# A change to a kernel

A Trainium2 kernel in raw Bass. Each change is traced through the code before it is run; then its result is given, and at the end why.

## The inputs

The reference program's inputs, by name, type and shape:

~~~text
x: float32 [16, 512, 128]
adj: int32 [16, 512, 512]
L0_gnn_W: float32 [128, 128]
L0_gnn_a_1: float32 [128, 1]
L0_gnn_a_2: float32 [128, 1]
L0_gnn_a_12: float32 [128, 128]
L0_gnn_W_1: float32 [128, 128]
L0_gnn_W_2: float32 [128, 128]
L0_ffn_gate_w: float32 [128, 16]
L0_ffn_gate_b: float32 [16]
L0_ffn_w1: float32 [16, 128, 256]
L0_ffn_b1: float32 [16, 256]
L0_ffn_w2: float32 [16, 256, 128]
L0_ffn_b2: float32 [16, 128]
L0_ffn_gamma: float32 [128]
L0_ffn_beta: float32 [128]
~~~

## The kernel

This version passes the check below. Parts that the changes do not touch are left out, as marked.

~~~python
from contextlib import ExitStack
import concourse.bass as bass
from concourse import mybir
F32 = mybir.dt.float32
BF16 = mybir.dt.bfloat16
I32 = mybir.dt.int32
U32 = mybir.dt.uint32
ALU = mybir.AluOpType
ACT = mybir.ActivationFunctionType
AX_X = mybir.AxisListType.X
P = 128
ALPHA = 0.2
NEG_INF = -9e15
EPS = 1e-5
def graph_attention_and_routed_experts(nc, x, adj, W, a_1, a_2, a_12, W_1, W_2, gate_w, gate_b, w1, b1, w2, b2,
                                       gamma, beta, out):
    G, N, D = x.shape
    TPG = N // P
    TILES = G * TPG
    TOK = G * N
    E, _, F = w1.shape
    FC = F // P
    K = 2
    assert D == P and N == 512 and FC == 2 and E == 16
    META = 1
    ROW = D + META
    TU = 16
    XS = 28
    YS = 16
    CH = 16
    BT = 4
    WS = 12
    NB = 8
    GROUPS = ((0, 10), (10, G))
    FULL = [(g1 - g0) * N * K // P for g0, g1 in GROUPS]
    REAL = [f + E - 1 for f in FULL]
    NT = sum(REAL)
    PLACES = [f + E for f in FULL]
    XT = sum(PLACES)
    SQ = 32
    XC = [-(-p // SQ) for p in PLACES]
    assert XT % TU == 0 and PLACES[0] % TU == 0
    TURNS = XT // TU
    BATCHES = -(-NT // BT)
    PER = 8
    SG = 3
    SD = 23
    YB = 6
    AB = 2
    VB = 4
    RB = 4
    PARTS = 3
    LAST_PARTS = ((0, 2), (2, 4))
    BURST = 4
    bins = [nc.dram_tensor(f"expert_bins_{u}", (sum(PLACES[:u + 1]) * P, ROW), F32, kind="Internal").ap()
            for u in range(2)]
    results = nc.dram_tensor("expert_results", (XT * P, D), F32, kind="Internal").ap()
    bias_parts = nc.dram_tensor("bias_parts", (PARTS, E, D), BF16, kind="Internal").ap()
    with ExitStack() as ctx:
        def sb(name, shape, dt=F32):
            return ctx.enter_context(nc.sbuf_tensor(name, shape, dt))
        def sem(name):
            return ctx.enter_context(nc.semaphore(name))
        bank = [ctx.enter_context(nc.psum_tensor(f"bank{i}", [P, 512], F32)) for i in range(8)]
        ident = sb("ident", [P, P])
        ident_bf = sb("ident_bf", [P, P], BF16)
        ones_bf = sb("ones_bf", [P, P], BF16)
        before_bf = sb("before_bf", [P, P], BF16)
        expert_no = sb("expert_no", [P, E])
        tile_row = sb("tile_row", [P, XT // SQ + 2])
        ones = sb("ones", [P, P])
        half = sb("half", [P, 2 * TPG])
        W_sb = sb("W_sb", [P, D])
        a12_sb = sb("a12_sb", [P, D])
        a1_sb = sb("a1_sb", [P, 1])
        a2_sb = sb("a2_sb", [P, 1])
        WT = sb("WT", [P, D])
        a12T = sb("a12T", [P, D])
        C_sb = sb("C_sb", [P, D])
        M_sb = sb("M_sb", [P, D])
        u1 = sb("u1", [P, 1])
        u2 = sb("u2", [P, 1])
        M_rows = sb("M_rows", [P, 2])
        W21 = sb("W21", [P, 2 * D])
        gate_sb = sb("gate_sb", [P, E])
        gate_bias = sb("gate_bias", [P, E])
        w2_sb = sb("w2_sb", [P, E * FC * D])
        b1_rows = sb("b1_rows", [E * FC, P])
        b1_cols = sb("b1_cols", [P, E * FC])
        b2_rows = sb("b2_rows", [E, D])
        b2_rest = sb("b2_rest", [E, 2, D])
        b2_part = sb("b2_part", [E, PARTS, D], BF16)
        b2_sum = sb("b2_sum", [PARTS * 32, E * D], BF16)
        gamma_all = sb("gamma_all", [P, D])
        beta_all = sb("beta_all", [P, D])
        x_sb = sb("x_sb", [P, TILES, D])
        row_min = sb("row_min", [P, TPG])
        row_sum = sb("row_sum", [P, TILES])
        gap = sb("gap", [P, TPG])
        gate_tanh = sb("gate_tanh", [P, TPG])
        with ExitStack() as graph_only:
            adj_sb = graph_only.enter_context(nc.sbuf_tensor("adj_sb", [P, TPG, N], I32))
            no_edge = graph_only.enter_context(nc.sbuf_tensor("no_edge", [P, TPG, N], BF16))
            relu4 = graph_only.enter_context(nc.sbuf_tensor("relu4", [P, 2, N], F32))
            prob = graph_only.enter_context(nc.sbuf_tensor("prob", [P, TPG, N], F32))
            vh = graph_only.enter_context(nc.sbuf_tensor("vh", [P, 2, TPG, 2 * D], F32))
            z = graph_only.enter_context(nc.sbuf_tensor("z", [P, TPG, D], F32))
            z_exp = graph_only.enter_context(nc.sbuf_tensor("z_exp", [P, TPG, D], F32))
        y = sb("y", [P, YS, D])
        yy = sb("yy", [P, YB, TPG, K * D])
        acc = sb("acc", [P, AB, TPG * D])
        feat = sb("feat", [P, TPG, D])
        featT = sb("featT", [P, 2, N])
        qT = sb("qT", [P, 2, N])
        probT = sb("probT", [P, TPG, N])
        rinv = sb("rinv", [P, TPG])
        bn = sb("bn", [P, 2 * TPG, 6])
        mv = sb("mv", [P, 2 * TPG, 2])
        var_eps = sb("var_eps", [P, 2 * TPG])
        rstd = sb("rstd", [P, 2 * TPG])
        feat_shift = sb("feat_shift", [P, TPG])
        row_out = sb("row_out", [P, RB, K, TPG, ROW])
        slots = sb("slots", [P, G, TPG, K], U32)
        x2T = sb("x2T", [P, N])
        logit = sb("logit", [P, TPG, E])
        top = sb("top", [P, TPG, 8])
        top_no = sb("top_no", [P, TPG, 8], U32)
        onehot = sb("onehot", [P, TPG * K, E])
        member = sb("member", [P, TPG, E], BF16)
        over = sb("over", [P, G + 1, E])
        tail_end = sb("tail_end", [P, G + 1, E])
        seg_end = sb("seg_end", [P, G, E])
        zeros = sb("zeros", [P, E])
        over_new = sb("over_new", [P, E])
        grown_up = sb("grown_up", [P, E], I32)
        grown = sb("grown", [P, E], I32)
        past_old = sb("past_old", [P, E])
        jump = sb("jump", [P, E])
        new_end = sb("new_end", [P, E])
        from_new = sb("from_new", [P, TPG, E])
        place = sb("place", [P, TPG, E])
        jumped = sb("jumped", [P, TPG, E])
        picked = sb("picked", [P, TPG * K, E])
        passed = [sb(f"passed{u}", [SQ, XC[u], (GROUPS[u][1] - GROUPS[u][0]) * E]) for u in range(2)]
        segment = [sb(f"segment{u}", [SQ, XC[u], SQ]) for u in range(2)]
        segment_row = [sb(f"segment_row{u}", [SQ, XC[u] * SQ]) for u in range(2)]
        segment_i = sb("segment_i", [1, XT], I32)
        expert_i = sb("expert_i", [1, XT], I32)
        xg = sb("xg", [P, XS, ROW])
        xgT = sb("xgT", [P, NB, P])
        w1_cur = sb("w1_cur", [P, WS, F])
        w1_all = sb("w1_all", [P, E, F])
        hidT = sb("hidT", [P, NB, F])
        final_mv = sb("final_mv", [P, VB, TPG, 2])
        final_var = sb("final_var", [P, VB, TPG])
        final_rstd = sb("final_rstd", [P, VB, TPG])
        final_root = sb("final_root", [P, VB, TPG])
        final_half = sb("final_half", [P, VB, TPG])
        s_early, s_gnn_w, s_late, s_const = sem("early_made"), sem("gnn_weights_loaded"), sem("late_loaded"), sem("constants_made")
        s_first_w, s_gate_w = sem("first_weights_loaded"), sem("gate_weights_loaded")
        s_M, s_u1, s_W21 = sem("query_weights_made"), sem("query_bias_steps"), sem("product_weights_centred")
        s_b1, s_b1_cols = sem("b1_transposed"), sem("b1_cols_copied")
        s_wt, s_wt_sb = sem("setup_matmul_done"), sem("setup_copied")
        s_x, s_adj = [sem(f"x_loaded_{u}") for u in range(3)], sem("adj_loaded")
        s_mask = sem("mask_made")
        s_bn, s_bn1, s_bn2 = sem("first_stats_made"), sem("feat_stats_made"), sem("row_stats_made")
        s_mv1, s_mv2 = sem("feat_variances_made"), sem("row_variances_made")
        s_rs1, s_rs2 = sem("feat_rstd_made"), sem("row_rstd_made")
        s_row_out, s_row_kept, s_slots = sem("row_out_copied"), sem("row_kept"), sem("slot_steps")
        s_pow = [sem("feat_rstd_step"), sem("row_rstd_step")]
        s_feat, s_x2n = sem("feat_made"), sem("rows_made")
        s_ft, s_ft_sb = sem("featT_done"), sem("featT_copied")
        s_qt, s_qt_sb = sem("qT_done"), sem("qT_copied")
        s_logit, s_fshift = sem("logits_done"), sem("feat_shift_made")
        s_hv, s_hv_sb = sem("vh_done"), sem("vh_copied")
        s_s, s_relu, s_em, s_exp = sem("scores_done"), sem("relu_made"), sem("masked_logits_made"), sem("prob_made")
        s_pt, s_pte, s_pto = sem("probT_done"), sem("probT_even_copied"), sem("probT_odd_copied")
        s_pv, s_z, s_e = sem("pv_done"), sem("z_made"), sem("elu_exp_made")
        s_zs, s_rinv = sem("z_steps"), sem("row_sums_inverted")
        s_x2t, s_x2t_sb = sem("x2T_done"), sem("x2T_copied")
        s_gate = sem("gate_steps")
        s_member, s_rank, s_slot = sem("member_made"), sem("rank_done"), sem("slots_made")
        s_bin = [sem(f"rows_in_bins_{r}") for r in range(RB)]
        s_tab, s_tab_done = sem("table_steps"), sem("table_made")
        s_blank, s_blank_bins = sem("blank_rows_made"), [[sem(f"bins_blanked_{u}_{c}") for c in range(PLACES[u] // CH)] for u in range(2)]
        s_blank_results = sem("unused_place_blanked")
        s_xg = [sem(f"tokens_loaded_{u}") for u in range(XS // BT)]
        s_tx, s_xgt = sem("xgT_done"), sem("xgT_copied")
        s_mm1, s_hr = sem("hidden_done"), sem("hidden_relu_made")
        s_w1 = sem("expert_w1_copied")
        s_mm2, s_y = sem("expert_out_done"), sem("expert_out_made")
        s_st = [sem(f"results_stored_{u}") for u in range(SG)]
        s_place = sem("places_made")
        s_gap, s_gtanh = sem("gap_made"), sem("gate_tanh_made")
        s_yy = [sem(f"results_loaded_{u}") for u in range(YB)]
        s_fvar = sem("final_var_made")
        s_sum, s_fs, s_beta = sem("tokens_summed"), sem("final_stats"), sem("beta_added")
        s_centred, s_fmv, s_frs, s_fo = sem("final_centred"), sem("final_mean_var"), sem("final_rstd"), sem("final_made")
        s_root, s_newton = sem("final_root_made"), sem("final_rstd_steps")
        s_out = sem("out_stored")
        s_b2, s_cut, s_parts = sem("b2_loaded"), sem("b2_cut_steps"), sem("b2_parts_stored")
        s_cleared, s_b2_sum = sem("b2_sum_cleared"), sem("b2_parts_loaded")
        s_yy_late, s_half_out = sem("late_results_loaded"), sem("last_half_made")
        s_settled = {name: sem(f"waited_{name}") for name in ("Pool", "DVE")}
        def wait_for(eng, s, value):
            if not isinstance(value, int) or value > 0:
                eng.wait_ge(s, value)
        def settle(eng):
            eng.sem_inc(s_settled[eng.engine.name], 1)
        def tiles_of(array, k):
            return array[:, k * TPG:(k + 1) * TPG] if isinstance(k, int) else array[:, bass.ds(k * TPG, TPG)]
        def xg_of(k):
            return x_sb[:, k * TPG:(k + 1) * TPG, :] if isinstance(k, int) else x_sb[:, bass.ds(k * TPG, TPG), :]
        def tile_at(array, k, i):
            t = k * TPG + i
            return array[:, bass.ds(t, 1)] if not isinstance(t, int) else array[:, t:t + 1]
        class Steps:
            def __init__(self, eng, s, turn, each, done=0):
                self.eng, self.s, self.turn, self.each, self.n = eng, s, turn, each, done
            def did(self, ins):
                ins.then_inc(self.s, 1)
                self.n += 1
            def wait(self):
                self.eng.wait_ge(self.s, self.turn * self.each + self.n)
            def end(self):
                assert self.n == self.each, (self.n, self.each)
        def turns(body, after=3):
            for k in range(-2, G + after):
                body(k, k % 2, k // 2)
        def has(k, back):
            return not isinstance(k, int) or 0 <= k - back < G
        named = [0]
        def int_registers(eng, table, at, n, high):
            named[0] += 1
            regs = [eng.alloc_register(f"{table.name}_{named[0]}_{i}") for i in range(n)]
            eng.reg_load(regs, table[0:1, bass.ds(at, n)] if not isinstance(at, int) else table[0:1, at:at + n])
            out = [nc.s_assert_within(eng.snap(r), 0, high, skip_runtime_bounds_check_because="made from counts")
                   for r in regs]
            return out, regs
        class TileNumbers:
            def __init__(self, eng, table, high):
                self.eng, self.table, self.high = eng, table, high
                self.held = {}
            def fetch(self, k):
                if k >= TURNS or k in self.held:
                    return
                old = self.held.pop(k - 2, None)
                if old is not None:
                    for r in old[1]:
                        self.eng.free_register(r)
                self.held[k] = int_registers(self.eng, self.table, k * TU, TU, self.high)
            def of(self, t):
                self.fetch(t // TU)
                return self.held[t // TU][0][t % TU]
            def ahead(self, t):
                if t % TU == TU // 2:
                    self.fetch(t // TU + 1)
        LAG = 3
        def pos(t):
            return t if t < REAL[0] else t - REAL[0] + PLACES[0]
        STATS = {g: 46 + 10 * g for g in range(G - 2)}
        CENTRE = {g: n + 1 for g, n in STATS.items()}
        FINAL = {g: n + 5 for g, n in STATS.items()}
        ROOT = {g: n + 7 for g, n in STATS.items()}
        STORE = {g: n + 28 for g, n in STATS.items()}
        def graph_at(t, where):
            found = [g for g, n in where.items() if n == t]
            return found[0] if found else None
        def begun(where, end):
            return sum(n < end for n in where.values())
        def group_of(t):
            u = 0 if t < REAL[0] else 1
            return (t - REAL[0] * u + 1) // PER + u * (REAL[0] // PER + 1)
        def last_tile(g):
            u = 0 if g < GROUPS[0][1] else 1
            return min(8 * (g - GROUPS[u][0] + 1) + E - 1, REAL[u]) - 1 + REAL[0] * u
        def tiles_for_gather(g, n):
            paced = last_tile(0) + 1 + (g * TPG * K + n) // BURST * (BURST + 1)
            return min(max(last_tile(g) + 1, paced), NT)
        def last_group(g):
            return group_of(last_tile(g))
        def chunks_used(u, g):
            def upto(n):
                return -(-min(8 * n + E - 1, REAL[u]) // CH) if n else 0
            n = g - GROUPS[u][0]
            return range(upto(n), upto(n + 1))
        TOKEN_BANKS, HIDDEN_BANKS, OUT_BANKS = (4, 5), (0, 1, 2, 3), (6, 7)
        ONE_OUT = 5
        def batch(b):
            return range(BT * b, min(BT * b + BT, NT))
        def loads(b):
            u = REAL[0]
            parts = (range(BT * b, min(BT * b + BT, u)), range(max(BT * b, u), batch(b)[-1] + 1))
            return [r for r in parts if len(r)]
        def loaded(eng, b):
            ring = XS // BT
            eng.wait_ge(s_xg[b % ring], 16 * sum(len(loads(c)) for c in range(b % ring, b + 1, ring)))
        def y_slot(t):
            return (pos(t) + 1) % YS
        def slot_user(t):
            return max((o for o in range(t) if pos(o) <= pos(t) - YS), default=-1)
        def stored_as(t):
            f = 0 if t < REAL[0] else REAL[0]
            return range(t, min(t + 2, f + REAL[f > 0])) if (t - f) % 2 else range(f, f + 1) if t == f else None
        def stored(eng, q):
            done = [t for t in range(NT) if stored_as(t) and group_of(t) <= q and group_of(t) % SG == q % SG]
            eng.wait_ge(s_st[q % SG], 16 * len(done))
        def pairs(b):
            return range(2 * b, 2 * b + len(batch(b)) // 2)
        def tokens_bank(b):
            return TOKEN_BANKS[b % 2]
        def hidden_bank(p):
            return HIDDEN_BANKS[p % 4]
        def out_bank(b):
            return OUT_BANKS[0] if b < ONE_OUT else OUT_BANKS[(b - ONE_OUT + 1) % 2]
        def out_user(b):
            return b - 1 if b < ONE_OUT else -1 if b == ONE_OUT else b - 2
        def xT_of(t):
            return bank[tokens_bank(t // BT)][:, t % BT * P:(t % BT + 1) * P]
        def hidden_of(t, c):
            o = t % 2 * F + c * P
            return bank[hidden_bank(t // 2)][:, o:o + P]
        def out_psum(t):
            return bank[out_bank(t // BT)][:, t % BT * D:(t % BT + 1) * D]
        def sums_of(g):
            return acc[:, g % AB, :]
        LATE = 5
        SPLIT_AT = 9
        CUTS = 5
        GATE_STEPS, SLOT_STEPS = 3, 6
        def bin_wait(eng, g):
            if g >= 0:
                eng.wait_ge(s_bin[g % RB], 16 * K * TPG * (g // RB + 1))
        block = ctx.enter_context(nc.Block())
        @block.sync
        def _(sp):
            x_v = x.rearrange("g (i p) d -> g p i d", p=P)
            adj_v = adj.rearrange("g (i p) j -> g p i j", p=P)
            def bcast(v, n):
                return v.rearrange("(a n) -> a n", a=1).to_broadcast((P, n))
            def load_x(g):
                sp.dma_start(xg_of(g), x_v[g]).then_inc(s_x[g % 3], 16)
            def load_adj(g):
                wait_for(sp, s_mask, g)
                sp.dma_start(adj_sb[:, :, :], adj_v[g]).then_inc(s_adj, 16)
            def blank(u, c):
                at = (c * CH + (PLACES[0] if u else 0)) * P
                sp.dma_start(bins[u][at:at + CH * P, :].rearrange("(p t) r -> p t r", p=P),
                             xg[:, 0:CH, :]).then_inc(s_blank_bins[u][c], 16)
            load_x(0)
            sp.dma_start(a2_sb[:, :], a_2).then_inc(s_first_w, 16)
            sp.dma_start(a1_sb[:, :], a_1).then_inc(s_first_w, 16)
            load_adj(0)
            load_x(1)
            sp.dma_start(gate_sb[:, :], gate_w).then_inc(s_gate_w, 16)
            sp.dma_start(gate_bias[:, :], bcast(gate_b, E)).then_inc(s_gate_w, 16)
            load_x(2)
            sp.wait_ge(s_blank, 1)
            blank(0, 0)
            sp.dma_start(results[REAL[0] * P:PLACES[0] * P, :], xg[:, 0, 0:D]).then_inc(s_blank_results, 16)
            for g in range(1, G):
                load_adj(g)
                if g in (1, 3, 5, 7, 9):
                    blank(0, (g + 1) // 2)
                if g in (10, 11, 13, 15):
                    blank(1, (g - 9) // 2 if g > 10 else 0)
                if g + 2 < G:
                    load_x(g + 2)
                if g == 2:
                    sp.dma_start(b1_rows[:, :], b1.rearrange("e (c p) -> (e c) p", p=P)).then_inc(s_late, 16)
                    sp.dma_start(gamma_all[:, :], bcast(gamma, D)).then_inc(s_late, 16)
                    sp.dma_start(beta_all[:, :], bcast(beta, D)).then_inc(s_late, 16)
                if g == 4:
                    sp.dma_start(w2_sb[:, :].rearrange("p (a d) -> p a d", d=D),
                                 w2.rearrange("e (c p) d -> p (e c) d", p=P)).then_inc(s_late, 16)
                if g == 4:
                    sp.dma_start(b2_rows[:, :], b2).then_inc(s_b2, 16)
                if g == 6:
                    sp.dma_start(w1_all[:, :, :], w1.rearrange("e p f -> p e f")).then_inc(s_late, 16)
                if g == SPLIT_AT + 2:
                    sp.wait_ge(s_cut, CUTS)
                    sp.dma_start(bias_parts.rearrange("j e d -> e j d"), b2_part[:, :, :]).then_inc(s_parts, 16)
                if g == SPLIT_AT + 3:
                    sp.wait_ge(s_parts, 16)
                    sp.wait_ge(s_cleared, 1)
                    for j in range(PARTS):
                        sp.dma_start(b2_sum[32 * j:32 * j + 1, :],
                                     bias_parts[j:j + 1].rearrange("j e d -> j (e d)")).then_inc(s_b2_sum, 16)
            out_v = out.rearrange("g (i p) d -> g p i d", p=P)
            def store(g):
                sp.wait_ge(s_fo, g + 1)
                sp.dma_start(out_v[g], xg_of(g)).then_inc(s_out, 16)
            def load_tokens(b):
                for r in loads(b):
                    u = 0 if r[0] < REAL[0] else 1
                    if r[0] in (0, REAL[0]):
                        for g in range(GROUPS[u][1] - RB, GROUPS[u][1]):
                            bin_wait(sp, g)
                    wait_for(sp, s_y, r[-1] - XS + 1)
                    v = r[0] % XS
                    sp.dma_start(xg[:, v:v + len(r), :],
                                 bins[u][pos(r[0]) * P:(pos(r[-1]) + 1) * P, :].rearrange("(t p) r -> p t r", p=P)).then_inc(
                        s_xg[r[0] // BT % (XS // BT)], 16)
            def store_results(t):
                r = stored_as(t)
                if r:
                    sp.wait_ge(s_y, r[-1] + 1)
                    v = y_slot(t)
                    sp.dma_start(results[pos(t) * P:(pos(r[-1]) + 1) * P, :].rearrange("(t p) d -> p t d", p=P),
                                 y[:, v:v + len(r), :]).then_inc(s_st[group_of(t) % SG], 16)
            for n in range(NT + SD):
                if n < NT and n % BT == 0:
                    load_tokens(n // BT)
                if n >= SD:
                    store_results(n - SD)
                if graph_at(n, STORE) is not None:
                    store(graph_at(n, STORE))
            for g in range(begun(STORE, NT + SD), G - 1):
                store(g)
            for c, (i0, i1) in enumerate(LAST_PARTS):
                sp.wait_ge(s_half_out, c + 1)
                sp.dma_start(out_v[G - 1][:, i0:i1, :], xg_of(G - 1)[:, i0:i1, :]).then_inc(s_out, 16)
            sp.wait_ge(s_out, 16 * (G + 1))
        @block.gpsimd
        def _(pool):
            nc.gpsimd.memset(ident[:, :], 0.0)
            nc.gpsimd.memset(before_bf[:, :], 1.0)
            nc.gpsimd.memset(ones_bf[:, :], 1.0)
            nc.gpsimd.memset(ones[:, :], 1.0)
            nc.gpsimd.memset(half[:, :], -0.5).then_inc(s_early, 1)
            pool.wait_ge(s_early, 1)
            nc.gpsimd.affine_select(ident[:, :], ident[:, :], [[-1, P]], ALU.not_equal, 1.0, base=0,
                                    channel_multiplier=1)
            nc.gpsimd.affine_select(before_bf[:, :], before_bf[:, :], [[1, P]], ALU.is_gt, 0.0, base=0,
                                    channel_multiplier=-1).then_inc(s_early, 1)
            pool.wait_ge(s_early, 2)
            nc.gpsimd.tensor_copy(ident_bf[:, :], ident[:, :])
            nc.gpsimd.iota(expert_no[:, :], [[1, E]], base=0, channel_multiplier=0,
                           allow_small_or_imprecise_dtypes=True)
            for u in range(2):
                at = XC[0] * u
                last = nc.gpsimd.iota(tile_row[:, at:at + XC[u]], [[P * SQ, XC[u]]], base=u * PLACES[0] * P,
                                      channel_multiplier=P, allow_small_or_imprecise_dtypes=True)
            last.then_inc(s_const, 1)
            def rstds(o, n, made, done):
                pool.wait_ge(made, n)
                settle(pool)
                nc.gpsimd.tensor_scalar(var_eps[:, o:o + TPG], mv[:, o:o + TPG, 1:2].rearrange("p a b -> p (a b)"), EPS,
                                        None, ALU.add).then_inc(s_pow[o // TPG], 1)
                pool.wait_ge(s_pow[o // TPG], n)
                if o == 0:
                    wait_for(pool, s_feat, n - 1)
                nc.gpsimd.tensor_tensor(rstd[:, o:o + TPG], var_eps[:, o:o + TPG], half[:, o:o + TPG],
                                        ALU.pow).then_inc(done, 1)
            def scatter_row(g, i, j):
                r = g % RB
                u = 0 if g < GROUPS[0][1] else 1
                if i == 0 and j == 0:
                    for c in chunks_used(u, g):
                        pool.wait_ge(s_blank_bins[u][c], 16)
                nc.gpsimd.indirect_dma_start(bins[u], bass.IndirectOffsetOnAxis(ap=slots[:, g, i, j:j + 1], axis=0),
                                             row_out[:, r, j, i, :], None).then_inc(s_bin[r], 16)
            def after_masked(k, i):
                if has(k, 0):
                    pool.wait_ge(s_em, k * TPG + i + 1)
            def after_prob(k, n):
                if has(k, 0):
                    pool.wait_ge(s_exp, k * TPG + n)
            def body(k, b, h):
                if k == 1:
                    nc.gpsimd.memset(b2_sum[:, :], 0.0).then_inc(s_cleared, 1)
                if k == G + 1:
                    rstds(TPG, k - 1, s_mv2, s_rs2)
                if has(k, 4):
                    pool.wait_ge(s_slot, k - 3)
                    pool.wait_ge(s_row_out, k - 3)
                    settle(pool)
                    scatter_row(k - 4, 0, 0)
                    after_masked(k, 0)
                    scatter_row(k - 4, 0, 1)
                    after_prob(k, 1)
                    scatter_row(k - 4, 1, 0)
                    after_masked(k, 1)
                    scatter_row(k - 4, 1, 1)
                if has(k, -2):
                    rstds(0, k + 3, s_mv1, s_rs1)
                if has(k, 4):
                    scatter_row(k - 4, 2, 0)
                if has(k, 2) and k <= G:
                    rstds(TPG, k - 1, s_mv2, s_rs2)
                if has(k, 4):
                    after_masked(k, 2)
                    scatter_row(k - 4, 2, 1)
                    after_masked(k, 3)
                    scatter_row(k - 4, 3, 0)
                    after_prob(k, 3)
                    scatter_row(k - 4, 3, 1)
            turns(body, 4)
            def gather_results(g):
                b, q = g % YB, last_group(g)
                for old in range(last_group(g - 1) + 1 if g else 0, q + 1):
                    stored(pool, old)
                wait_for(pool, s_sum, g - YB + 1)
                rows = (pos(max(t for t in range(NT) if group_of(t) == q)) + 1) * P
                for i in range(TPG):
                    for j in range(K):
                        pool.wait_ge(s_y, tiles_for_gather(g, i * K + j))
                        done = s_yy_late if g == G - 1 and i >= LAST_PARTS[1][0] else s_yy[b]
                        nc.gpsimd.indirect_dma_start(yy[:, b, i, j * D:(j + 1) * D], None, results[0:rows, :],
                                                     bass.IndirectOffsetOnAxis(ap=slots[:, g, i, j:j + 1],
                                                                               axis=0)).then_inc(done, 16)
            pool.wait_ge(s_blank_results, 16)
            for g in range(G):
                gather_results(g)
        @block.scalar
        def _(act):
            act.dma_start(W_sb[:, :], W).then_inc(s_first_w, 16)
            act.dma_start(a12_sb[:, :], a_12).then_inc(s_first_w, 16)
            act.preload_act_table(ACT.Exp)
            act.dma_start(W21[:, 0:D], W_2).then_inc(s_gnn_w, 16)
            act.dma_start(W21[:, D:2 * D], W_1).then_inc(s_gnn_w, 16)
            def copied(ins):
                ins.then_inc(s_wt_sb, 1)
            act.wait_ge(s_wt, 1)
            copied(nc.scalar.copy(WT[:, :], bank[0][:, 0:P]))
            copied(nc.scalar.copy(a12T[:, :], bank[0][:, P:2 * P]))
            act.wait_ge(s_wt, 2)
            copied(nc.scalar.copy(C_sb[:, :], bank[1][:, 0:D]))
            copied(nc.scalar.copy(u1[:, :], bank[1][:, D:D + 1]))
            copied(nc.scalar.copy(u2[:, :], bank[1][:, D + 1:D + 2]))
            def pt_copy(g, i):
                n = g * TPG + i
                act.wait_ge(s_pt, n + 1)
                wait_for(act, s_pv, n + 1 - TPG)
                nc.scalar.copy(probT[:, i, :], bank[2 + i % 2][:, :]).then_inc(s_pto if i % 2 else s_pte, 1)
            def relu(k, i):
                act.wait_ge(s_s, k * TPG + i + 1)
                nc.scalar.activation(relu4[:, i % 2, :], bank[i % 2][:, :], ACT.Relu, scale=4.0).then_inc(s_relu, 1)
            def exps(k, i):
                act.wait_ge(s_em, k * TPG + i + 1)
                nc.scalar.activation(prob[:, i, :], prob[:, i, :], ACT.Exp, bias=row_min[:, i:i + 1], scale=-1.0,
                                     accum_out=tile_at(row_sum, k, i)).then_inc(s_exp, 1)
            def elu_exp(g):
                act.wait_ge(s_z, g + 1)
                nc.scalar.activation(z_exp[:, :, :], z[:, :, :], ACT.Exp).then_inc(s_e, 1)
            def rows_copy(g):
                act.wait_ge(s_x2t, g + 1)
                nc.scalar.copy(x2T[:, :], bank[7][:, :]).then_inc(s_x2t_sb, 1)
            def products_copy(k, b):
                for pair in range(2):
                    act.wait_ge(s_hv, 2 * k + pair + 1)
                    if pair == 0:
                        wait_for(act, s_z, k - 1)
                    nc.scalar.copy(vh[:, b, 2 * pair:2 * pair + 2, :].rearrange("p a b -> p (a b)"),
                                   bank[4 + pair][:, :]).then_inc(s_hv_sb, 1)
            def features_copy(g, b):
                act.wait_ge(s_ft, g + 1)
                nc.scalar.activation(featT[:, b, :], bank[4][:, :], ACT.Identity, bias=ones[:, 0:1]).then_inc(s_ft_sb, 1)
            def queries_copy(g, b):
                act.wait_ge(s_qt, g + 1)
                if g == 0:
                    act.wait_ge(s_u1, 2)
                nc.scalar.activation(qT[:, b, :], bank[5][:, :], ACT.Identity, bias=u1[:, :]).then_inc(s_qt_sb, 1)
            def rows_out(g):
                act.wait_ge(s_x2n, g + 1)
                nc.scalar.copy(row_out[:, g % RB, 1, :, 0:D], row_out[:, g % RB, 0, :, 0:D]).then_inc(s_row_out, 1)
            def features(g):
                act.wait_ge(s_fshift, g + 1)
                wait_for(act, s_ft, g)
                for c in range(TPG):
                    last = nc.scalar.activation(feat[:, c, :], x_sb[:, g * TPG + c, :], ACT.Identity,
                                                bias=feat_shift[:, c:c + 1], scale=rstd[:, c:c + 1])
                last.then_inc(s_feat, 1)
            def gate_weights(g):
                act.wait_ge(s_gap, g + 1)
                nc.scalar.activation(gate_tanh[:, :], gap[:, :], ACT.Tanh, scale=-0.5).then_inc(s_gtanh, 1)
                act.wait_ge(s_gtanh, g + 1)
                for j in range(K):
                    nc.scalar.activation(row_out[:, g % RB, j, :, D:D + 1].rearrange("p a b -> p (a b)"), gate_tanh[:, :],
                                         ACT.Identity, bias=ones[:, 0:1], scale=1.0 - 2.0 * j)
            def body(k, b, h):
                if has(k, 0):
                    relu(k, 0)
                if has(k, 1):
                    pt_copy(k - 1, 0)
                if has(k, 0):
                    relu(k, 1)
                    exps(k, 0)
                if has(k, 3):
                    rows_copy(k - 3)
                if has(k, 1):
                    pt_copy(k - 1, 1)
                if has(k, 0):
                    products_copy(k, b)
                if has(k, 1):
                    pt_copy(k - 1, 2)
                    pt_copy(k - 1, 3)
                if has(k, 2):
                    elu_exp(k - 2)
                if has(k, 0):
                    exps(k, 1)
                    relu(k, 2)
                if has(k, -1):
                    features_copy(k + 1, 1 - b)
                if has(k, 3):
                    gate_weights(k - 3)
                    rows_out(k - 3)
# ... lines 608 to 619 left out
            def tokens_copy(b):
                act.wait_ge(s_tx, b + 1)
                wait_for(act, s_mm1, 2 * b - 2)
                n, o = len(batch(b)), BT * b % NB
                nc.scalar.copy(xgT[:, o:o + n, :].rearrange("p a d -> p (a d)"),
                               bank[tokens_bank(b)][:, 0:n * P]).then_inc(s_xgt, 1)
            def hidden_relu(p):
                act.wait_ge(s_mm1, p + 1)
                wait_for(act, s_mm2, p // 2 - 1)
                for t in (2 * p, 2 * p + 1):
                    e = experts.of(pos(t))
                    for c in range(FC):
                        r = nc.scalar.activation(hidT[:, t % NB, c * P:(c + 1) * P], hidden_of(t, c), ACT.Relu,
                                                 bias=b1_cols[:, bass.ds(e * FC + c, 1)])
                r.then_inc(s_hr, 1)
                for t in (2 * p, 2 * p + 1):
                    experts.ahead(pos(t))
            def final_root_of(g):
                act.wait_ge(s_fvar, g + 1)
                nc.scalar.activation(final_root[:, g % VB, :], final_var[:, g % VB, :], ACT.Sqrt).then_inc(s_root, 1)
# ... lines 640 to 656 left out
            for b in range(1, BATCHES):
# ... lines 658 to 672 left out
                for t in batch(b):
                    if graph_at(t, ROOT) is not None:
                        final_root_of(graph_at(t, ROOT))
            for g in range(begun(ROOT, NT), G - 1):
                final_root_of(g)
            for c, (i0, i1) in enumerate(LAST_PARTS):
# ... lines 679 to 682 left out
        def _(pe):
            mm = nc.tensor.matmul
            def keep_warm(n):
                for _ in range(n):
                    mm(bank[7][:, 0:P], ident[:, :], ident[:, :], start=True, stop=True)
# ... lines 688 to 702 left out
            def prob_transposes(g, i):
                pe.wait_ge(s_exp, g * TPG + i + 1)
                wait_for(pe, s_pto if i % 2 else s_pte, g * 2 + i // 2)
                for c in range(TPG):
                    last = nc.tensor.transpose(bank[2 + i % 2][:, c * P:(c + 1) * P], prob[:, i, c * P:(c + 1) * P],
                                               ident[:, :])
                last.then_inc(s_pt, 1)
            def scores(k, b, i):
                if i == 0:
                    pe.wait_ge(s_mask, k + 1)
                    pe.wait_ge(s_qt_sb, k + 1)
                wait_for(pe, s_em, k * TPG + i - 1)
                mm(bank[i % 2][:, :], ident_bf[:, :], no_edge[:, i, :], start=True, stop=False)
                mm(bank[i % 2][:, :], qT[:, b, i * P:(i + 1) * P], featT[:, b, :], start=False, stop=True).then_inc(s_s, 1)
            def values(g, b, i):
                if i == 0:
                    wait_for(pe, s_z, g)
                    pe.wait_ge(s_hv_sb, 2 * g + 2)
                pe.wait_ge(s_pto if i % 2 else s_pte, g * 2 + i // 2 + 1)
                for c in range(TPG):
                    last = mm(bank[6][:, i * P:(i + 1) * P], probT[:, i, c * P:(c + 1) * P], vh[:, b, c, 0:D],
                              start=(c == 0), stop=(c == TPG - 1))
                last.then_inc(s_pv, 1)
            def ranks(g):
                pe.wait_ge(s_member, g + 1)
                for a in range(TPG + 1):
                    o = bank[7][:, E * (a + 1):E * (a + 2)]
                    for c in range(a):
                        last = mm(o, ones_bf[:, :], member[:, c, :], start=(c == 0), stop=(a == TPG and c == a - 1))
                    if a < TPG:
                        last = mm(o, before_bf[:, :], member[:, a, :], start=(a == 0), stop=True)
                last.then_inc(s_rank, 1)
            def features_products(k, b):
                pe.wait_ge(s_ft_sb, k + 1)
                pe.wait_ge(s_qt_sb, k + 1)
                if k == 0:
                    pe.wait_ge(s_W21, 1)
                for i in range(TPG):
                    last = mm(bank[4 + i // 2][:, (i % 2) * 2 * D:(i % 2 + 1) * 2 * D],
                              featT[:, b, i * P:(i + 1) * P], W21[:, :], start=True, stop=True)
                    if i % 2:
                        last.then_inc(s_hv, 1)
            def rows_transposes(g):
                pe.wait_ge(s_x2n, g + 1)
                wait_for(pe, s_slot, g)
                for c in range(TPG):
                    last = nc.tensor.transpose(bank[7][:, c * P:(c + 1) * P], row_out[:, g % RB, 0, c, 0:D], ident[:, :])
                last.then_inc(s_x2t, 1)
            def logits(g):
                pe.wait_ge(s_x2t_sb, g + 1)
                if g == 0:
                    pe.wait_ge(s_gate_w, 16 * 2)
                for c in range(TPG):
                    last = mm(bank[7][:, E * (c + 1):E * (c + 2)], x2T[:, c * P:(c + 1) * P], gate_sb[:, :],
                              start=True, stop=True)
                last.then_inc(s_logit, 1)
            def features_transposes(g):
                pe.wait_ge(s_feat, g + 1)
                wait_for(pe, s_hv_sb, 2 * g - 1)
                for i in range(TPG):
                    last = nc.tensor.transpose(bank[4][:, i * P:(i + 1) * P], feat[:, i, :], ident[:, :])
                last.then_inc(s_ft, 1)
            def queries(g, b):
                pe.wait_ge(s_ft_sb, g + 1)
                wait_for(pe, s_hv_sb, 2 * g)
                mm(bank[5][:, :], M_sb[:, :], featT[:, b, :], start=True, stop=True).then_inc(s_qt, 1)
            def query_sums():
                pe.wait_ge(s_M, 3)
                mm(bank[0][:, 0:1], M_sb[:, :], ones[:, 0:1], start=True, stop=True).then_inc(s_wt, 1)
# ... lines 772 to 821 left out
            def tokens_transposes(b):
                if b < 2:
                    pe.wait_ge(*graph_reads[tokens_bank(b)])
                wait_for(pe, s_xgt, b - 1)
                loaded(pe, b)
                for t in batch(b):
                    last = nc.tensor.transpose(xT_of(t), xg[:, t % XS, 0:D], ident[:, :])
                last.then_inc(s_tx, 1)
            def first(b):
                pe.wait_ge(s_xgt, b + 1)
                for p in pairs(b):
                    if p < 4:
                        pe.wait_ge(*graph_reads[hidden_bank(p)])
                    wait_for(pe, s_hr, p - 3)
                    pe.wait_ge(s_w1, 2 * p + 2)
                    for t in (2 * p, 2 * p + 1):
                        for c in range(FC):
                            m1 = mm(hidden_of(t, c), w1_cur[:, t % WS, c * P:(c + 1) * P], xgT[:, t % NB, :], start=True,
                                    stop=True)
                    m1.then_inc(s_mm1, 1)
            def second(b):
                if out_user(b) < 0:
                    pe.wait_ge(*graph_reads[out_bank(b)])
                else:
                    pe.wait_ge(s_y, BT * out_user(b) + BT)
                for t in batch(b):
                    e = experts.of(pos(t))
# ... lines 849 to 891 left out
        def _(dve):
            V = nc.vector
            def xt(k, i):
                t = k * TPG + i
                return x_sb[:, t, :] if isinstance(t, int) else x_sb[:, bass.ds(t, 1), :].rearrange("p a d -> p (a d)")
            def mask(k):
                dve.wait_ge(s_adj, 16 * (k + 1))
                wait_for(dve, s_s, k * TPG)
                V.tensor_scalar(no_edge[:, :, :], adj_sb[:, :, :], 0.0, NEG_INF, ALU.is_le, ALU.mult).then_inc(s_mask, 1)
            def stats(k, o, s_stats, s_made):
                settle(dve)
                for i in range(TPG):
                    last = V.bn_stats(bn[:, o + i, :], xt(k, i))
                last.then_inc(s_stats, 1)
                dve.wait_ge(s_stats, k + 1)
                settle(dve)
                for i in range(TPG):
                    last = V.bn_aggr(mv[:, o + i, :], bn[:, o + i, :])
                last.then_inc(s_made, 1)
            V.memset(mv[:, :, :], 1.0).then_inc(s_bn, 1)
            dve.wait_ge(s_bn, 1)
            def scores(k, i):
                dve.wait_ge(s_relu, k * TPG + i + 1)
                wait_for(dve, s_pt, (k - 1) * TPG + i + 1)
                settle(dve)
                V.tensor_tensor_reduce(prob[:, i, :], bank[i % 2][:, :], relu4[:, i % 2, :], -ALPHA, 3e38,
                                       ALU.add, ALU.min, row_min[:, i:i + 1]).then_inc(s_em, 1)
            def inverse_sums(g):
                dve.wait_ge(s_exp, (g + 1) * TPG)
                V.reciprocal(rinv[:, :], tiles_of(row_sum, g)).then_inc(s_rinv, 1)
            def elu_parts(g, b):
                dve.wait_ge(s_rinv, g + 1)
                dve.wait_ge(s_pv, (g + 1) * TPG)
                for i in range(TPG):
                    last = V.scalar_tensor_tensor(out=z[:, i, :], in0=bank[6][:, i * P:(i + 1) * P],
                                                  scalar=rinv[:, i:i + 1], in1=vh[:, b, i, D:2 * D], op0=ALU.mult,
                                                  op1=ALU.add)
                last.then_inc(s_z, 1)
            def elu_sum(g):
                zs = Steps(dve, s_zs, g, 2)
                dve.wait_ge(s_z, g + 1)
                zs.did(V.scalar_tensor_tensor(out=xg_of(g), in0=z[:, :, :], scalar=0.0, in1=xg_of(g),
                                              op0=ALU.max, op1=ALU.add))
                dve.wait_ge(s_e, g + 1)
                zs.wait()
                zs.did(V.scalar_tensor_tensor(out=xg_of(g), in0=z_exp[:, :, :], scalar=1.0, in1=xg_of(g),
                                              op0=ALU.min, op1=ALU.add))
                zs.wait()
                zs.end()
            def feature_shift(g):
                dve.wait_ge(s_rs1, g + 1)
                wait_for(dve, s_feat, g)
                V.scalar_tensor_tensor(out=feat_shift[:, :], in0=mv[:, 0:TPG, 0:1].rearrange("p a b -> p (a b)"), scalar=-1.0,
                                       in1=rstd[:, 0:TPG], op0=ALU.mult, op1=ALU.mult).then_inc(s_fshift, 1)
            def rows(g):
                dve.wait_ge(s_rs2, g + 1)
                bin_wait(dve, g - RB)
                for i in range(TPG):
                    last = V.tensor_scalar(row_out[:, g % RB, 0, i, 0:D], xt(g, i), mv[:, TPG + i, 0:1],
                                           rstd[:, TPG + i:TPG + i + 1], ALU.subtract, ALU.mult)
                last.then_inc(s_x2n, 1)
            def query_weights():
                dve.wait_ge(s_wt_sb, 5)
                dve.wait_ge(s_wt, 3)
                V.tensor_reduce(M_rows[:, 0:1], bank[2][:, 0:D], AX_X, ALU.add).then_inc(s_M, 1)
                dve.wait_ge(s_M, 1)
                V.tensor_scalar(M_rows[:, 1:2], M_rows[:, 0:1], u2[:, 0:1], -1.0 / D, ALU.subtract, ALU.mult).then_inc(s_M, 1)
                dve.wait_ge(s_M, 2)
                V.tensor_scalar(M_sb[:, :], bank[2][:, 0:D], M_rows[:, 1:2], None, ALU.add).then_inc(s_M, 1)
            def query_bias():
                dve.wait_ge(s_wt, 4)
                V.scalar_tensor_tensor(out=u1[:, :], in0=bank[1][:, 2 * D:2 * D + 1], scalar=-1.0 / D, in1=u1[:, :],
                                       op0=ALU.mult, op1=ALU.add).then_inc(s_u1, 1)
                V.scalar_tensor_tensor(out=W21[:, :], in0=bank[3][:, 0:2 * D], scalar=-1.0 / D, in1=W21[:, :],
                                       op0=ALU.mult, op1=ALU.add).then_inc(s_W21, 1)
                dve.wait_ge(s_wt, 5)
                dve.wait_ge(s_u1, 1)
                V.tensor_tensor(u1[:, :], u1[:, :], bank[0][:, 0:1], ALU.subtract).then_inc(s_u1, 1)
            def first_stats(g):
                dve.wait_ge(s_x[g % 3], 16 * (g // 3 + 1))
                stats(g, 0, s_bn1, s_mv1)
# ... lines 973 to 985 left out
            def body(k, b, h):
# ... lines 987 to 1023 left out
                if has(k, 3):
                    slot(k - 3)
                if has(k, 2) and k < G:
                    rows(k - 2)
                if k == G - 2:
# ... lines 1029 to 1036 left out
            def gate(g):
# ... lines 1038 to 1045 left out
                for i in range(TPG):
                    last = V.max(top[:, i, :], logit[:, i, :])
                s.did(last)
                s.wait()
# ... lines 1050 to 1064 left out
            def slot(g):
                s, u = Steps(dve, s_slots, g, SLOT_STEPS), 0 if g < GROUPS[0][1] else 1
                counted = bank[7][:, (TPG + 1) * E:(TPG + 2) * E]
                def each(a):
                    return a.rearrange("p (a e) -> p a e", a=1).to_broadcast((P, TPG, E))
# ... lines 1070 to 1092 left out
                if g + 1 < GROUPS[u][1]:
                    V.tensor_tensor(tail_end[:, g + 1, :], tail_end[:, g, :], new_end[:, :], ALU.max)
                s.wait()
                V.tensor_tensor(place[:, :, :], place[:, :, :], jumped[:, :, :], ALU.add).then_inc(s_place, 1)
# ... lines 1097 to 1125 left out
            def weights_copy(t):
                e = experts.of(pos(t))
                wait_for(dve, s_mm1, (t - WS) // 2 + 1)
                V.tensor_copy(w1_cur[:, t % WS, :], w1_all[:, bass.ds(e, 1), :].rearrange("p a f -> p (a f)")).then_inc(s_w1, 1)
            def weights_copies(b):
                for t in batch(b):
                    weights_copy(t)
                    experts.ahead(pos(t))
# ... lines 1134 to 1142 left out
            def add_beta(g):
                V.scalar_tensor_tensor(out=xg_of(g), in0=xg_of(g), scalar=-1.0,
                                       in1=beta_all[:, :].rearrange("p (a d) -> p a d", a=1).to_broadcast((P, TPG, D)),
                                       op0=ALU.add, op1=ALU.add).then_inc(s_beta, 1)
            def out_of(t):
                v = t % XS
                dve.wait_ge(s_mm2, t // BT + 1)
                o = slot_user(t)
                if o >= 0 and (slot_user(t - 1) < 0 or group_of(o) != group_of(slot_user(t - 1))):
                    stored(dve, group_of(o))
                V.scalar_tensor_tensor(out=y[:, y_slot(t), :], in0=out_psum(t), scalar=xg[:, v, D:D + 1], in1=xg[:, v, 0:D],
                                       op0=ALU.mult, op1=ALU.add).then_inc(s_y, 1)
            def final_stats(g):
                dve.wait_ge(s_yy[g % YB], 16 * TPG * K * (g // YB + 1))
                wait_for(dve, s_fo, g - AB + 1)
                V.tensor_tensor(sums_of(g).rearrange("p (a d) -> p a d", a=TPG), yy[:, g % YB, :, 0:D], yy[:, g % YB, :, D:2 * D],
                                ALU.add).then_inc(s_sum, 1)
                dve.wait_ge(s_sum, g + 1)
                for i in range(TPG):
                    r = V.bn_stats(bn[:, i, :], sums_of(g)[:, i * P:(i + 1) * P])
                r.then_inc(s_fs, 1)
            def final_variance(g):
                dve.wait_ge(s_fs, g + 1)
                for i in range(TPG):
                    r = V.bn_aggr(final_mv[:, g % VB, i, :], bn[:, i, :])
                r.then_inc(s_fmv, 1)
            def variance_eps(g):
                dve.wait_ge(s_fmv, g + 1)
                V.tensor_scalar(final_var[:, g % VB, :], final_mv[:, g % VB, :, 1:2].rearrange("p a b -> p (a b)"), K * K * EPS,
                                None, ALU.add).then_inc(s_fvar, 1)
            def centre(g):
                for i in range(TPG):
                    o = sums_of(g)[:, i * P:(i + 1) * P]
                    r = V.scalar_tensor_tensor(out=o, in0=o, scalar=final_mv[:, g % VB, i, 0:1], in1=gamma_all[:, :],
                                               op0=ALU.subtract, op1=ALU.mult)
                r.then_inc(s_centred, 1)
            def final_sum(g):
                dve.wait_ge(s_frs, g + 1)
                dve.wait_ge(s_centred, g + 1)
                dve.wait_ge(s_beta, g + 1)
                for i in range(TPG):
                    r = V.scalar_tensor_tensor(out=xt(g, i), in0=sums_of(g)[:, i * P:(i + 1) * P],
                                               scalar=final_rstd[:, g % VB, i:i + 1], in1=xt(g, i), op0=ALU.mult, op1=ALU.add)
                r.then_inc(s_fo, 1)
# ... lines 1187 to 1212 left out
            stats(g, TPG, s_bn2, s_mv2)
            for t in range(NT):
                b = t // BT
                if t % BT == 0:
# ... lines 1217 to 1227 left out
                if t == 17:
                    tile_table(1)
                if 18 <= t < 18 + 2 * G and t % 2:
                    add_beta((t - 18) // 2)
                if graph_at(t, STATS) is not None:
                    final_stats(graph_at(t, STATS))
                    final_variance(graph_at(t, STATS))
                    variance_eps(graph_at(t, STATS))
                if graph_at(t, CENTRE) is not None:
                    centre(graph_at(t, CENTRE))
# ... lines 1238 to 1240 left out
            def last_part(c, i0, i1):
# ... lines 1242 to 1285 left out
                r.then_inc(s_half_out, 1)
            first, centred, ended = begun(STATS, NT), begun(CENTRE, NT), begun(FINAL, NT)
            for g in range(ended, G - 1):
                if g >= first:
# ... lines 1290 to 1298 left out
_INS = ["x", "adj", "L0_gnn_W", "L0_gnn_a_1", "L0_gnn_a_2", "L0_gnn_a_12", "L0_gnn_W_1", "L0_gnn_W_2", "L0_ffn_gate_w",
        "L0_ffn_gate_b", "L0_ffn_w1", "L0_ffn_b1", "L0_ffn_w2", "L0_ffn_b2", "L0_ffn_gamma", "L0_ffn_beta"]
def kernel(**inputs):
# ... lines 1302 to 1307 left out
    for name in _INS:
        a = _np.ascontiguousarray(inputs[name])
        arrays[f"in_{name}_dram"] = a
        args.append(nc.dram_tensor(f"in_{name}_dram", a.shape, _mybir.dt.from_np(a.dtype), kind="ExternalInput").ap())
    out = nc.dram_tensor("out_0_dram", arrays["in_x_dram"].shape, _mybir.dt.float32, kind="ExternalOutput").ap()
# ... lines 1313 to 1316 left out
~~~

## The check

Each version is built for the chip and then run in the instruction-level simulator with its race detector on. The run must end, and the outputs must be finite and agree with the reference within bounds. A version can fail by a data race, a semaphore race, a deadlock, NaN or inf, wrong values, a read of memory that it has not written, or a refusal by the build. The simulator fills memory that was never written with NaN and refuses most reads of bytes that still belong to an earlier tile.

## Change 1, to the kernel above

~~~diff
--- before.py
+++ after.py
@@ -51,7 +51,7 @@
     RB = 4
     PARTS = 3
     LAST_PARTS = ((0, 2), (2, 4))
-    BURST = 4
+    PAUSE_BEHIND, PAUSE, PAUSED = (0, 1), 280, 11
     bins = [nc.dram_tensor(f"expert_bins_{u}", (sum(PLACES[:u + 1]) * P, ROW), F32, kind="Internal").ap()
             for u in range(2)]
     results = nc.dram_tensor("expert_results", (XT * P, D), F32, kind="Internal").ap()
@@ -118,6 +118,7 @@
         mv = sb("mv", [P, 2 * TPG, 2])
         var_eps = sb("var_eps", [P, 2 * TPG])
         rstd = sb("rstd", [P, 2 * TPG])
+        idle_sb = sb("idle", [P, PAUSE], BF16)
         feat_shift = sb("feat_shift", [P, TPG])
         row_out = sb("row_out", [P, RB, K, TPG, ROW])
         slots = sb("slots", [P, G, TPG, K], U32)
@@ -191,6 +192,7 @@
         s_mm2, s_y = sem("expert_out_done"), sem("expert_out_made")
         s_st = [sem(f"results_stored_{u}") for u in range(SG)]
         s_place = sem("places_made")
+        s_pause = sem("pauses_over")
         s_gap, s_gtanh = sem("gap_made"), sem("gate_tanh_made")
         s_yy = [sem(f"results_loaded_{u}") for u in range(YB)]
         s_fvar = sem("final_var_made")
@@ -258,7 +260,7 @@
         LAG = 3
         def pos(t):
             return t if t < REAL[0] else t - REAL[0] + PLACES[0]
-        STATS = {g: 46 + 10 * g for g in range(G - 2)}
+        STATS = {g: 48 + 12 * g for g in range(G - 2)}
         CENTRE = {g: n + 1 for g, n in STATS.items()}
         FINAL = {g: n + 5 for g, n in STATS.items()}
         ROOT = {g: n + 7 for g, n in STATS.items()}
@@ -274,9 +276,6 @@
         def last_tile(g):
             u = 0 if g < GROUPS[0][1] else 1
             return min(8 * (g - GROUPS[u][0] + 1) + E - 1, REAL[u]) - 1 + REAL[0] * u
-        def tiles_for_gather(g, n):
-            paced = last_tile(0) + 1 + (g * TPG * K + n) // BURST * (BURST + 1)
-            return min(max(last_tile(g) + 1, paced), NT)
         def last_group(g):
             return group_of(last_tile(g))
         def chunks_used(u, g):
@@ -460,6 +459,14 @@
                         pool.wait_ge(s_blank_bins[u][c], 16)
                 nc.gpsimd.indirect_dma_start(bins[u], bass.IndirectOffsetOnAxis(ap=slots[:, g, i, j:j + 1], axis=0),
                                              row_out[:, r, j, i, :], None).then_inc(s_bin[r], 16)
+                if g >= G - 4:
+                    pause(j)
+            pauses = [0]
+            def pause(j):
+                if j in PAUSE_BEHIND:
+                    wait_for(pool, s_pause, pauses[0])
+                    nc.gpsimd.memset(idle_sb[:, :], 0.0).then_inc(s_pause, 1)
+                    pauses[0] += 1
             def after_masked(k, i):
                 if has(k, 0):
                     pool.wait_ge(s_em, k * TPG + i + 1)
@@ -504,11 +511,13 @@
                 rows = (pos(max(t for t in range(NT) if group_of(t) == q)) + 1) * P
                 for i in range(TPG):
                     for j in range(K):
-                        pool.wait_ge(s_y, tiles_for_gather(g, i * K + j))
+                        pool.wait_ge(s_y, min(last_tile(g) + 1 + i * K + j, NT))
                         done = s_yy_late if g == G - 1 and i >= LAST_PARTS[1][0] else s_yy[b]
                         nc.gpsimd.indirect_dma_start(yy[:, b, i, j * D:(j + 1) * D], None, results[0:rows, :],
                                                      bass.IndirectOffsetOnAxis(ap=slots[:, g, i, j:j + 1],
                                                                                axis=0)).then_inc(done, 16)
+                        if g < PAUSED:
+                            pause(j)
             pool.wait_ge(s_blank_results, 16)
             for g in range(G):
                 gather_results(g)
~~~

### Trace

1. Hunks in order.
   - `BURST` becomes `PAUSE_BEHIND, PAUSE, PAUSED = (0, 1), 280, 11`.
   - SBUF gains `idle_sb`, [128, 280] BF16, between `rstd` and `feat_shift`.
   - A semaphore `s_pause` is added.
   - `STATS` goes from 46+10g to 48+12g. `CENTRE`, `FINAL`, `ROOT` and `STORE` follow it.
   - `tiles_for_gather` is deleted.
   - `scatter_row` calls `pause(j)` for g >= G-4, and `pause` is a Pool memset of `idle_sb`.
   - Each gather waits on `s_y` for `min(last_tile(g) + 1 + i * K + j, NT)`, and pauses follow gathers with g < 11.

2. Constants. Taking G=16 from the blanking at g=15 and the second group, TPG=4, FULL=[80,48], REAL=[95,63], NT=158, PLACES=[96,64], XT=160. `XT % TU == 0` holds.

3. Does `idle_sb` disturb the overlay of `y`, `yy`, `acc` on the graph-only buffers? Graph-only: 8192+4096+4096+8192+8192+2048+2048 = 36864 bytes. `y`+`yy`+`acc`: 8192+24576+4096 = 36864. The overlay ends exactly before `feat`, and `idle_sb` is declared after it, so no alias changes. Later buffers move by 560 bytes plus alignment padding, a multiple of 4.

4. Does space suffice? Before the graph buffers 63684 bytes; with the overlay 100548; through `rstd` 119316; with `idle_sb` 119876; through `slots` 136916; through `expert_i` 150292. Then `xg` 14448, `xgT` 4096, `w1_cur` 12288, `w1_all` 16384, `hidT` 8192 and the final arrays 384 give 206084. The Trainium skill's SBUF page puts the usable part at about 208 KiB, 212992 bytes. Nearly 7 KiB remain; alignment padding of small arrays does not use that.

5. Are the memsets of `idle_sb` ordered among themselves? Quoted: `wait_for(pool, s_pause, pauses[0])`, memset `.then_inc(s_pause, 1)`, `pauses[0] += 1`.
   - First: value 0, no wait, semaphore becomes 1.
   - Second: waits for 1. A middle one, number 33 (first gather), waits for 32, because graphs 12..15 gave 4*8=32.
   - Last: 32 + 11*8 = 120 pauses, waiting for 119.
   `turns` is a Python loop, so the count is static. Only Pool increments and only Pool waits, with each increment finished before the next memset. Nobody reads `idle_sb`. There is no race on data or semaphore.

6. Is the memset legal, and are the names bound? It is a BF16 SBUF output on GpSimd with no PSUM operand. `pause` and `pauses` are defined below `scatter_row` but before `turns(body, 4)` calls it. In `gather_results`, j is 0 or 1, both in `PAUSE_BEHIND`. The neighbours are indirect DMAs on `row_out`, `slots`, `yy`, and rstd operations on other buffers. A pause waits on nothing outside Pool, so it cannot close a cycle. Sharing a port with VectorE costs only time.

7. Can a gather now read results before they are stored? The looser `s_y` threshold is not what proves the store. `stored(pool, old)` runs for every group up to `last_group(g)`.
   - g=0: last_tile 22, group 23//8=2, groups 0..2, tiles 0..22.
   - g=9: last_tile 94, group 11, tiles to 94; the blank place 95 is covered by `s_blank_results`.
   - g=10: last_tile 117, group 14. g=15: last_tile 157, group 19.
   `rows` ends at the last tile of that group. Store pairs start at odd offsets: (5,6) is group 0 and (7,8) group 1, so no pair crosses `rows`. Later stores lie past it.

8. Is the first write of `yy` over `no_edge`, `prob` and `vh` less protected? The old first threshold was last_tile(0)+1 = 23; the new one is 22+1+0 = 23. Later gathers on Pool follow that wait in program order. The same ordering point holds. For slot reuse, `wait_for(pool, s_sum, g - YB + 1)` remains: g=6 needs 1, g=15 needs 10.

9. Can counts of `s_yy` mix? Gather g+6 starts only after `s_sum` >= g+1, which follows the DVE wait for gather g. In graph 15 the `i >= 2` gathers go to `s_yy_late`, as before.

10. Can DVE at `STATS` wait for a gather that needs a tile DVE has not produced? The placement of `out_of` inside the loop is left out.
   - New g=0: t=48, the last gather wants 23+7=30, distance 18.
   - Old g=1: t=56, paced = 23 + 15//4*5 = 38, distance 18, same residue mod 4.
   - New g=1: t=60, wants 38, distance 22. g=8: t=144, wants 94. g=9: t=156, wants 102.
   The tightest new case equals an accepted old one in both distance and batch phase, and the rest are looser. Stores for gather 0 need SP at n=22+23=45, where the token load for tile 47 needs only `s_y` >= 20. No cycle appears there.

11. FINAL precedes ROOT numerically: can DVE and ACT lock up? New FINAL[0]=53 and ROOT[0]=55, residues 1 and 3 in batch 13. Old g=1 had 61 and 63, residues 1 and 3 in batch 15. Spacing 12 keeps this phase for every graph. `final_newton` is left out, but its relation to these points is not altered. SP's STORE[0]=76 waits for work that DVE does at 53, while the loads already issued cover that tile; SP's position relative to FINAL stays 23.

12. Do the rings and the tail agree with the slower schedule?
   - `final_stats(g)` waits for `s_fo` >= g-1, and FINAL[g-1] = 41+12g lies before STATS[g] = 48+12g. The two `acc` slots are safe.
   - Tail: STATS[9]=156 and CENTRE[9]=157 are in the loop and FINAL[9]=161 is out, so first=10, centred=10, ended=9. Old: STATS[11]=156, CENTRE[11]=157, FINAL[11]=161 gave 12, 12, 11. The shape is the same.
   - ACT: ROOT[8]=151 in, ROOT[9]=163 out, so its tail starts at 9, matching `ended`.
   - SP: STORE[8]=172 is below 181 and STORE[9]=184 is out, so the rest 9..14 follow. Every graph is stored once; `16 * (G + 1)` still holds.
   - `add_beta` runs at odd t from 19 to 49; FINAL[0]=53 waits on `s_beta` anyway.

13. Late gathers: g=15 wants min(158+n, 158) = 158, which DVE reaches. Inside the loop DVE waits for gathers up to 9 only, and those need `s_sum` of at most 4. No cycle.

14. Forecast. No fault emerges. The riskiest new access is the earlier gather from `results` into `yy`, closed by `stored(pool, old)` and `wait_for(pool, s_sum, g - YB + 1)`. The residual doubt lies in the omitted DVE tail and `final_newton`, whose phases match the old schedule. The version is expected to pass.

Verdict before the run: it passes the check (chance of passing: 90 in 100).

### Result

The version passed the check. It also gave the right result on a Trainium2 chip.

## Why change 1 passed

A near version failed with a data race:

~~~text
RaceCondition: Single-core race (core 0)
WRITE(y) without proper synchronization with prior op WRITE(adj_sb) which is Pool instruction #191, but this WRITE is only synchronized with Pool instructions through #185.
Prior Instruction I-1041 :  PL Memset wait:S[pauses_over]>=7 out=[dt.int32@adj_sb_set:[[2048, 128], [1, 280]]] mode=Const constant=0  update:S[pauses_over]++1
[cut]
~~~

From that version to this one:

~~~diff
--- before.py
+++ after.py
@@ -119,4 +119,5 @@
         var_eps = sb("var_eps", [P, 2 * TPG])
         rstd = sb("rstd", [P, 2 * TPG])
+        idle_sb = sb("idle", [P, PAUSE], BF16)
         feat_shift = sb("feat_shift", [P, TPG])
         row_out = sb("row_out", [P, RB, K, TPG, ROW])
@@ -460,6 +461,4 @@
                                              row_out[:, r, j, i, :], None).then_inc(s_bin[r], 16)
                 if g >= G - 4:
-                    if g == G - 4 and i == 0 and j == 0:
-                        pool.wait_ge(s_mask, G)
                     pause(j)
             pauses = [0]
@@ -467,5 +466,5 @@
                 if j in PAUSE_BEHIND:
                     wait_for(pool, s_pause, pauses[0])
-                    nc.gpsimd.memset(adj_sb[:, 0, 0:PAUSE], 0).then_inc(s_pause, 1)
+                    nc.gpsimd.memset(idle_sb[:, :], 0.0).then_inc(s_pause, 1)
                     pauses[0] += 1
             def after_masked(k, i):
~~~

The risky new write is the pause. It runs on Pool during the scatters of the last four graphs and again behind the gathers, and nothing on another engine waits for `s_pause`. It is therefore safe if no other instruction uses its target; otherwise some other wait must order it with every such use.

Here the target is `idle_sb = sb("idle", [P, PAUSE], BF16)`. It is allocated outside `graph_only` and used only by `nc.gpsimd.memset(idle_sb[:, :], 0.0)`. The memsets are ordered among themselves by `wait_for(pool, s_pause, pauses[0])`.

The near version wrote `adj_sb[:, 0, 0:PAUSE]` instead. `adj_sb` opens the `graph_only` block, and `y` is allocated first after that block closes, so both start at the same bytes. The 280 int32 elements cover 1120 bytes per partition, which are `y` slots 0 and 1 and part of slot 2.

The message names the memset that waits for `pauses_over` >= 7. That is the eighth pause, behind the last scatter of graph 12. The later write of `y`, likely `out_of` on the Vector engine, was synchronized with Pool only through #185, while the memset was #191.

The rule comes from the code and the message: a filler write with no consumer still needs ordering against every later user of its bytes, aliases included.

The gathers stay protected by `stored(pool, old)` and by the `s_sum` wait.

The trace in hindsight. The forecast was right. Steps 3 and 5 decide it: `idle_sb` lies past the overlay and only the pauses touch it. Both overlay sums recount to 36864 bytes, and the step 4 total to 206084.

Step 10 has one false number: "Stores for gather 0 need SP at n=22+23=45". `stored_as(22)` is None, because tile 22 is stored with 21 by `store_results(21)`, at n=44. The load of tiles 44 to 47 is issued at that same n and needs `s_y` >= 20, so the conclusion stands. Step 7 calls the `s_y` threshold looser, which does not hold for every gather: the last gather of graph 0 now waits for 30 where `tiles_for_gather` gave 28. Step 8 also leaves out `relu4`, which `yy` covers too; neither point changes the verdict.

Steps 10 to 12 rested partly on left-out lines: the placement of `out_of`, `final_newton` and the DVE tail. The pass settles those doubts for the simulator, and the chip run gave the right result.

To carry over. When a filler instruction is added to delay a queue, check that its scratch target shares no bytes with a buffer allocated after a closed scope, since nothing else waits for the filler. A private buffer outside that scope removes the need for cross-engine ordering.
